# A change to a kernel

A Trainium2 kernel in raw Bass. Each change is traced through the code before it is run; then its result is given, and at the end why.

## The inputs

From the reference program:

~~~python
kernel_name = 'mk_adaln_d1_jaxref_r4_0bc225'
~~~

The reference program's inputs, by name, type and shape:

~~~text
L0_attn_x: float32 [8, 2048, 256]
L0_attn_w_qkv: float32 [256, 1536]
L0_attn_b_qkv: float32 [1536]
L0_attn_w_fc: float32 [512, 256]
L0_attn_b_fc: float32 [256]
L0_attn_gamma: float32 [256]
L0_attn_beta: float32 [256]
L0_ffn_W_r: float32 [256, 256]
L0_ffn_W_k: float32 [256, 256]
L0_ffn_W_v: float32 [256, 256]
L0_ffn_mu_r: float32 [256]
L0_ffn_mu_k: float32 [256]
L0_c: float32 [8, 256]
L0_wmod: float32 [256, 1536]
~~~

## The kernel

This version passes the check below. Parts that the changes do not touch are left out, as marked.

~~~python
from contextlib import ExitStack
import concourse.bass as bass
from concourse import mybir
F32 = mybir.dt.float32
F32R = mybir.dt.float32r
ALU = mybir.AluOpType
ACT = mybir.ActivationFunctionType
AX = mybir.AxisListType.X
P = 128
def adaln_block(nc, x, w_qkv, b_qkv, w_fc, b_fc, gamma, beta, w_r, w_k, w_v, mu_r, mu_k, c, wmod, out):
    B, L, D = x.shape
    HD = w_fc.shape[0]
    DX = 64
    H = HD // DX
    KD = D // P
    NP = H // 2
    CT = 512
    CH = L // CT
    NT = CT // P
    LAST = D - 1
    QK = 2 * HD
    SM_SCALE = float(DX) ** -0.5
    EPS_LN, EPS_ATT = 1e-5, 1e-6
    assert (KD, NP, NT, CH) == (2, 4, 4, 4)
    x_v = x.rearrange("b (j t p) d -> b j p t d", p=P, t=NT)
    out_v = out.rearrange("b (j t p) d -> b j p t d", p=P, t=NT)
    with ExitStack() as ctx:
        def sb(name, shape):
            return ctx.enter_context(nc.sbuf_tensor(name, shape, F32))
        def part(name, shape):
            return ctx.enter_context(nc.sbuf_tensor(name, shape, F32R))
        def bank(name):
            return ctx.enter_context(nc.psum_tensor(name, [P, 512], F32))
        def sem(name):
            return ctx.enter_context(nc.semaphore(name))
        gram = bank("gram")
        tr = [bank(f"tr{h}") for h in range(KD)]
        att = [bank(f"att{q}") for q in range(2)]
        work = [bank(f"work{w}") for w in range(3)]
        def r_banks(alone):
            return (att[0], att[1]) if alone else (work[2], work[0])
        def k_banks(alone):
            return (gram, work[2]) if alone else (work[1], work[2])
        def att_banks(j, alone):
            return tr if alone and j == 1 else att
        ident = sb("ident", [P, P])
        ident_c = sb("ident_c", [P, KD, D])
        last_c = sb("last_c", [P, D])
        neg_half, half, quarter, minus_one, eps_att = (
            sb(n, [P, NT]) for n in ("neg_half", "half", "quarter", "minus_one", "eps_att"))
        wqkv_sb = sb("wqkv_sb", [P, KD, 3 * HD])
        wqk_last = sb("wqk_last", [P, QK])
        bv_col = sb("bv_col", [P, NP])
        wfc_c = sb("wfc_c", [P, NP, D])
        w_r_t = sb("w_r_t", [P, KD, D])
        w_k_t = sb("w_k_t", [P, KD, D])
        w_v_t = sb("w_v_t", [P, KD, D])
        mu_col = sb("mu_col", [P, 2, KD])
        wv_t = sb("wv_t", [P, NP, D])
        th_c = sb("th_c", [P, KD * B])
        silu_u = sb("silu_u", [P, KD * B])
        silu = sb("silu", [P, KD * B])
        mod_col = sb("mod_col", [P, 8, B])
        vb_col = sb("vb_col", [P, NP, B])
        col8 = sb("col8", [B, 2])
        fc_mean = sb("fc_mean", [P, NP])
        scratch = nc.dram_tensor("row_scratch", [B, 5 * D + QK], F32)
        rows = sb("rows", [P, 4, D])
        g_row = sb("g_row", [P, D])
        mod_now = sb("mod_now", [P, 4])
        wvf_hi = part("wvf_hi", [P, KD, D])
        wvf_lo = part("wvf_lo", [P, KD, D])
        d_now = sb("d_now", [P, KD])
        neg_d = sb("neg_d", [P, 1])
        wqk_aug = sb("wqk_aug", [P, KD, QK])
        wv_aug = sb("wv_aug", [P, NP, D])
        res = sb("res", [P, KD, D])
        g_sb = sb("g_sb", [P, KD, D])
        gq = sb("gq", [P, KD, HD])
        s_max = sb("s_max", [P, NP])
        s_dif = sb("s_dif", [P, NP, DX])
        s_exp = sb("s_exp", [P, NP, DX])
        s_sum = sb("s_sum", [P, NP])
        s_inv = sb("s_inv", [P, NP])
        attn = sb("attn", [P, NP, P])
        m_sb = sb("m_sb", [P, KD, D])
        x_in = sb("x_in", [P, CH, NT, D])
        z = sb("z", [P, 2, NT, D])
        z_t = sb("z_t", [P, CH, KD, CT])
        st_a = sb("st_a", [P, CH, NT, 6])
        ag_a = sb("ag_a", [P, CH, 8, NT])
        ssq = sb("ssq", [P, 2, NT])
        sq = sb("sq", [P, NT, D])
        ve_o = sb("ve_o", [P, 2, NT])
        rs_o = sb("rs_o", [P, 2, NT])
        t_buf = sb("t_buf", [P, NT, D])
        x2 = sb("x2", [P, CH, NT, D])
        st_2 = sb("st_2", [P, 2, NT, 6])
        ag_2 = sb("ag_2", [P, 2, 8, NT])
        z2 = sb("z2", [P, NT, D])
        h2t = sb("h2t", [P, KD, 1 + L])
        mx = sb("mx", [P, 2, 2, KD, CT])
        xr, xk = mx[:, 0], mx[:, 1]
        k_hi, k_lo = (part(n, [P, 2, KD, CT]) for n in ("k_hi", "k_lo"))
        y = sb("y", [P, 2, NT, D])
        dif = t_buf[:].rearrange("p t d -> p (t d)").rearrange("p (k n) -> p k n", k=KD)
        pv_t = gq[:].rearrange("p m (n d) -> p (m n) d", d=D)
        def y_buf(j, alone):
            return x_in[:, j] if alone else y[:, j % 2]
        def k_split(j):
            return k_hi[:, j % 2], k_lo[:, j % 2]
        def o_banks(j, alone):
            return att if alone and j == CH - 1 else work[0:2]
        def mixed(j, alone):
            return (z_t[:, 2 * j - CH], z_t[:, 2 * j - CH + 1]) if alone and j >= CH // 2 else (xr[:, j % 2], xk[:, j % 2])
        wmod_sb = h2t[:, :, 1:1 + 6 * D]
        w_ffn = y[:].rearrange("p s t d -> p (s t d)")[:, 0:3 * KD * D].rearrange(
            "p (n k d) -> p n k d", n=3, k=KD)
        NR = 5 * D + QK
        CB, CA, QB, GB = 0, D, 2 * D, 2 * D + QK
        room8 = mx[0:B].rearrange("p m s k n -> p (m s k n)")
        row8 = room8[:, 0:NR]
        tmp8 = room8[:, NR:NR + 4 * D].rearrange("p (n d) -> p n d", n=4)
        bqk8 = z2[0:B].rearrange("p t d -> p (t d)")
        c_sb, gamma8, beta8, bfc8 = (t_buf[0:B, n] for n in range(4))
        ident_ready = sem("ident_ready")
        const_ready = sem("const_ready")
        pool_step = sem("pool_step")
        c_loaded = sem("c_loaded")
# ... lines 130 to 174 left out
        score_done = sem("score_done")
        sm_step = sem("sm_step")
        s_dif_ready = sem("s_dif_ready")
        exp_done = sem("exp_done")
        attn_ready = sem("attn_ready")
        pv_done = sem("pv_done")
        pv_ready = sem("pv_ready")
        m_done = sem("m_done")
        m_ready = sem("m_ready")
        x_loaded = [sem(f"x_loaded{j}") for j in range(CH)]
        st_a_done = sem("st_a_done")
        ag_a_step = sem("ag_a_step")
        rs_a_ready = sem("rs_a_ready")
        z_ready = sem("z_ready")
        z_turned = sem("z_turned")
        z_used = sem("z_used")
        z_t_ready = sem("z_t_ready")
        x2_rowed = [sem(f"x2_rowed{j}") for j in range(CH)]
        x2_filled = [sem(f"x2_filled{j}") for j in range(CH)]
        att_done = sem("att_done")
        ssq_ready = sem("ssq_ready")
        ve_o_done = sem("ve_o_done")
        rs_o_ready = sem("rs_o_ready")
        t_done = sem("t_done")
        x2_ready = sem("x2_ready")
        st_2_done = sem("st_2_done")
        ag_2_step = sem("ag_2_step")
        rs_2_step = sem("rs_2_step")
        rs_2_ready = sem("rs_2_ready")
        z2_ready = sem("z2_ready")
        z2_turned = sem("z2_turned")
        h2_ready = sem("h2_ready")
        dif_done = sem("dif_done")
        xk_mixed = sem("xk_mixed")
        xr_mixed = sem("xr_mixed")
        k_done = sem("k_done")
        k_pos_ready = sem("k_pos_ready")
        k_sq_ready = sem("k_sq_ready")
        k_hi_ready = sem("k_hi_ready")
        k_lo_ready = sem("k_lo_ready")
        r_done = sem("r_done")
        th_ready = sem("th_ready")
        o_done = sem("o_done")
        ro_ready = sem("ro_ready")
        x2_stored = [sem(f"x2_stored{j}") for j in range(CH)]
        y_end_stored = sem("y_end_stored")
        y_end_ready = sem("y_end_ready")
        y_stored = [sem(f"y_stored{s}") for s in range(2)]
        def wait_past(eng, semaphore, count):
            if not isinstance(count, int) or count > 0:
                eng.wait_ge(semaphore, count)
        block = ctx.enter_context(nc.Block())
        @block.sync
        def _(sp):
            def load_x(b, j):
                sp.dma_start(x_in[:, j], x_v[b, j]).then_inc(x_loaded[j], 16)
            def load_ca_row(b):
                src = scratch[b, CA:CA + D].partition_broadcast(P)
                sp.dma_start(rows[:, 3], src).then_inc(ca_loaded, 16)
            def load_edges(b):
                sp.dma_start(wqk_aug[P - 1:P, KD - 1, :], scratch[b, QB:QB + QK].unsqueeze(0)).then_inc(edge_loaded, 16)
                sp.dma_start(res[P - 1:P, KD - 1, :], scratch[b, CB:CB + D].unsqueeze(0)).then_inc(edge_loaded, 16)
            def load_gates(b):
                src = scratch[b, GB:GB + 2 * D].partition_broadcast(P)
                sp.dma_start(rows[:, 0:2].rearrange("p r d -> p (r d)"), src).then_inc(gates_loaded, 16)
            def load_gb(b):
                src = scratch[b, GB + 2 * D:NR].partition_broadcast(P)
                sp.dma_start(rows[:, 2], src).then_inc(gb_loaded, 16)
            def next_x(b, j):
                sp.wait_ge(z_ready, CH * (b - 1) + j + 1)
                load_x(b, j)
            def next_ca(b):
                sp.wait_ge(m_ready, b)
                sp.wait_ge(wv_ready, b)
                load_ca_row(b)
                load_edges(b)
            def next_gates(b):
                for j in range(CH):
                    sp.wait_ge(x2_rowed[j], 16 * b)
                sp.wait_ge(now_step, 3 * b - 2)
                load_gates(b)
            def next_gb(b):
                sp.wait_ge(now_ready, b)
                load_gb(b)
            def store_x2(b, j):
                sp.wait_ge(x2_ready, CH * b + j + 1)
                sp.dma_start(out_v[b, j], x2[:, j]).then_inc(x2_stored[j], 16)
            def row_x2(b, j):
                sp.dma_start(x2[:, j], rows[:, 1].unsqueeze(1).to_broadcast([P, NT, D])).then_inc(x2_rowed[j], 16)
            def renew_x2(b, j):
                sp.wait_ge(gates_loaded, 16 * (b + 1))
                sp.wait_ge(x2_stored[j], 16 * b)
                sp.wait_ge(z2_ready, CH * (b - 1) + j + 1)
                row_x2(b, j)
            def row_steps(b, far):
                next_gates(b + 1)
                if far:
                    next_x(b + 2, 0)
                    next_x(b + 2, 1)
                store_x2(b, 0)
                renew_x2(b + 1, 0)
                if far:
                    next_x(b + 2, 2)
                store_x2(b, 1)
                renew_x2(b + 1, 1)
                next_gb(b + 1)
                if far:
                    next_x(b + 2, 3)
                store_x2(b, 2)
                renew_x2(b + 1, 2)
                store_x2(b, 3)
                renew_x2(b + 1, 3)
                if far:
                    next_ca(b + 2)
# ... lines 289 to 316 left out
            row_steps(0, True)
            with sp.Fori(1, B - 2) as b:
                row_steps(b, True)
            row_steps(B - 2, False)
            for j in range(CH - 1):
                store_x2(B - 1, j)
            for q in range(2):
                half = slice(2 * q, 2 * q + 2)
                sp.wait_ge(y_end_ready, q + 1)
                sp.dma_start(out_v[B - 1, CH - 1, :, half], y_buf(CH - 1, True)[:, half]).then_inc(y_end_stored, 16)
            sp.wait_ge(y_stored[0], 16 * B * CH // 2)
            sp.wait_ge(y_stored[1], 16 * (B * CH // 2 - 1))
            sp.wait_ge(y_end_stored, 32)
        @block.gpsimd
        def _(pool):
            def build_constants():
                nc.gpsimd.memset(ident[:], 0.0).then_inc(pool_step, 1)
                nc.gpsimd.memset(ident_c[:], -1.0 / D).then_inc(pool_step, 1)
                nc.gpsimd.memset(last_c[:], -1.0 / D).then_inc(pool_step, 1)
                pool.wait_ge(pool_step, 3)
                nc.gpsimd.affine_select(out=ident[:], in_=ident[:], compare_op=ALU.not_equal, fill=1.0, base=0,
                                        pattern=[[-1, P]], channel_multiplier=1).then_inc(ident_ready, 1)
                nc.gpsimd.affine_select(out=ident_c[:], in_=ident_c[:], compare_op=ALU.not_equal, fill=1.0 - 1.0 / D,
                                        base=0, pattern=[[P, KD], [-1, D]], channel_multiplier=1).then_inc(const_ready, 1)
                nc.gpsimd.memset(last_c[:, LAST:D], 1.0 - 1.0 / D).then_inc(const_ready, 1)
                nc.gpsimd.memset(half[:], 0.5).then_inc(const_ready, 1)
                nc.gpsimd.memset(minus_one[:], -1.0).then_inc(const_ready, 1)
                nc.gpsimd.memset(quarter[:], 0.25).then_inc(const_ready, 1)
                nc.gpsimd.memset(eps_att[:], EPS_ATT).then_inc(const_ready, 1)
                nc.gpsimd.memset(neg_half[:], -0.5).then_inc(const_ready, 1)
                nc.gpsimd.memset(attn[:], 0.0).then_inc(const_ready, 1)
                nc.gpsimd.memset(h2t[:, :, 0:1], 0.0).then_inc(const_ready, 1)
                nc.gpsimd.memset(z[:, :, :, LAST:D], 1.0).then_inc(const_ready, 1)
                pool.wait_ge(const_ready, 10)
            def layernorm_factors(i, st, ag, st_done, ag_step, ready, eps):
                pool.wait_ge(st_done, i + 1)
                nc.gpsimd.tensor_tensor(ag[:, 0], st[:, :, 1], st[:, :, 4], ALU.add)
                nc.gpsimd.tensor_tensor(ag[:, 1], st[:, :, 1], st[:, :, 4], ALU.subtract)
                nc.gpsimd.tensor_tensor(ag[:, 2], st[:, :, 2], st[:, :, 5], ALU.add).then_inc(ag_step, 1)
                pool.wait_ge(ag_step, 4 * i + 1)
                nc.gpsimd.tensor_tensor(ag[:, 3], ag[:, 0], half[:], ALU.mult)
                nc.gpsimd.tensor_tensor(ag[:, 4], ag[:, 1], ag[:, 1], ALU.mult)
                nc.gpsimd.tensor_scalar(ag[:, 5], ag[:, 2], 1.0 / D, eps, ALU.mult, ALU.add).then_inc(ag_step, 1)
                pool.wait_ge(ag_step, 4 * i + 2)
                nc.gpsimd.tensor_tensor(ag[:, 4], ag[:, 4], quarter[:], ALU.mult).then_inc(ag_step, 1)
                pool.wait_ge(ag_step, 4 * i + 3)
                nc.gpsimd.tensor_tensor(ag[:, 6], ag[:, 4], ag[:, 5], ALU.add).then_inc(ag_step, 1)
                pool.wait_ge(ag_step, 4 * i + 4)
                nc.gpsimd.tensor_tensor(ag[:, 7], ag[:, 6], neg_half[:], ALU.pow).then_inc(ready, 1)
            def rstd_a(b, j):
                layernorm_factors(CH * b + j, st_a[:, j], ag_a[:, j], st_a_done, ag_a_step, rs_a_ready, EPS_LN)
            def rstd_2(b, j):
                i, ag = CH * b + j, ag_2[:, j % 2]
                layernorm_factors(i, st_2[:, j % 2], ag, st_2_done, ag_2_step, rs_2_step, EPS_LN)
                nc.gpsimd.tensor_tensor(ag[:, 0], ag[:, 3], minus_one[:], ALU.mult).then_inc(rs_2_step, 1)
                pool.wait_ge(rs_2_step, 2 * i + 2)
                nc.gpsimd.tensor_tensor(ag[:, 1], ag[:, 0], ag[:, 7], ALU.mult).then_inc(rs_2_ready, 1)
            def rstd_o(b, j):
                i, s = CH * b + j, j % 2
                pool.wait_ge(ssq_ready, i + 1)
                nc.gpsimd.tensor_tensor(ve_o[:, s], ssq[:, s], eps_att[:], ALU.add).then_inc(ve_o_done, 1)
                pool.wait_ge(ve_o_done, i + 1)
                nc.gpsimd.tensor_tensor(rs_o[:, s], ve_o[:, s], neg_half[:], ALU.pow).then_inc(rs_o_ready, 1)
            def fill_x2(b, j):
                pool.wait_ge(x2_rowed[j], 16 * (b + 1))
                nc.gpsimd.dma_start(x2[:, j], x_v[b, j], accum_op=ALU.add).then_inc(x2_filled[j], 16)
            def prep_wv(b):
                centre_wv(b)
                bias_wv(b)
            def centre_wv(b):
                pool.wait_ge(ca_loaded, 16 * (b + 1))
                wait_past(pool, m_ready, b)
                nc.gpsimd.tensor_tensor(wv_aug[:], wv_t[:], rows[:, 3].unsqueeze(1).to_broadcast([P, NP, D]),
                                        ALU.mult).then_inc(wv_step, 1)
                pool.wait_ge(wv_step, 2 * b + 1)
                nc.gpsimd.tensor_tensor(wv_aug[:, :, 0:LAST], wv_aug[:, :, 0:LAST],
                                        wv_aug[:, :, LAST:D].to_broadcast([P, NP, LAST]), ALU.subtract).then_inc(wv_step, 1)
            def bias_wv(b):
                pool.wait_ge(wv_step, 2 * b + 2)
                pool.wait_ge(vb_ready, 1)
                nc.gpsimd.tensor_copy(wv_aug[:, :, LAST], vb_col[:, :, b]).then_inc(wv_ready, 1)
            def add_y(b, j, alone=False):
                i = CH * b + j
                pool.wait_ge(ro_ready, 2 * i + 2)
                pool.wait_ge(x2_stored[j], 16 * (b + 1))
                nc.gpsimd.dma_start(out_v[b, j], y_buf(j, alone), accum_op=ALU.add).then_inc(y_stored[j % 2], 16)
            def row_steps(b, first, far):
                n = b + 1
                rstd_o(b, 0)
                if not first:
                    add_y(b - 1, 2)
                    fill_x2(b, 2)
                rstd_2(b, 0)
                if first:
                    rstd_o(b, 1)
                    rstd_a(n, 2)
                    rstd_2(b, 1)
                    rstd_o(b, 2)
                    rstd_a(n, 3)
                else:
                    prep_wv(n)
                    rstd_o(b, 1)
                    rstd_2(b, 1)
                    rstd_o(b, 2)
                    add_y(b - 1, 3)
                    fill_x2(b, 3)
                rstd_2(b, 2)
                rstd_o(b, 3)
                if first:
                    prep_wv(n)
                add_y(b, 0)
                fill_x2(n, 0)
                rstd_2(b, 3)
                if far:
                    rstd_a(n + 1, 0)
                    rstd_a(n + 1, 1)
                add_y(b, 1)
                fill_x2(n, 1)
                if far:
                    rstd_a(n + 1, 2)
                    rstd_a(n + 1, 3)
            def last_row(b):
                rstd_o(b, 0)
# ... lines 440 to 454 left out
            for j in range(CH):
                rstd_a(0, j)
            pool.wait_ge(w_copied, 2)
            pool.wait_ge(row8_b_ready, 1)
            centre_wv(0)
            rstd_a(1, 0)
            rstd_a(1, 1)
            bias_wv(0)
            for j in range(CH):
                fill_x2(0, j)
            row_steps(0, True, True)
            with pool.Fori(1, B - 2) as b:
                row_steps(b, False, True)
            row_steps(B - 2, False, False)
            last_row(B - 1)
        @block.scalar
        def _(act):
            def load_weights():
                act.dma_start(bqk8, b_qkv[0:QK].partition_broadcast(B)).then_inc(bias_loaded, 16)
                act.dma_start(bfc8, b_fc.partition_broadcast(B)).then_inc(bias_loaded, 16)
# ... lines 475 to 486 left out
            def tanh_c():
                act.wait_ge(c_turned, 1)
                nc.scalar.activation(th_c[:], work[0][:, 0:KD * B], ACT.Tanh, scale=0.5).then_inc(c_tanh, 1)
            def copy_weights(first, dsts):
                for n, (dst, src) in enumerate(dsts):
                    act.wait_ge(w_turned, first + n + 1)
                    nc.scalar.activation(dst.rearrange("p a d -> p (a d)"), src[:], ACT.Copy).then_inc(w_copied, 1)
            def copy_z_t(b, j):
                i = CH * b + j
                for h in range(KD):
                    act.wait_ge(z_turned, 2 * i + h + 1)
                    nc.scalar.activation(z_t[:, j, h], tr[h][:], ACT.Copy).then_inc(z_t_ready, 1)
            def copy_gram(b):
                act.wait_ge(z_used, CH * (b + 1))
                nc.scalar.activation(g_sb[:, 0], gram[:, 0:D], ACT.Copy)
                nc.scalar.activation(g_sb[:, 1, P:D], gram[:, D:D + P], ACT.Copy).then_inc(g_up_ready, 1)
            def copy_gram_low(b):
                act.wait_ge(gram_turned, b + 1)
                nc.scalar.activation(g_sb[:, 1, 0:P], gram[:, D + P:2 * D], ACT.Copy).then_inc(g_ready, 1)
            def copy_gq(b):
                for m in range(KD):
                    act.wait_ge(gq_done, 2 * b + m + 1)
                    nc.scalar.activation(gq[:, m], att[m][:], ACT.Copy).then_inc(gq_ready, 1)
            def exps(b):
                act.wait_ge(s_dif_ready, b + 1)
                nc.scalar.activation(s_exp[:], s_dif[:], ACT.Exp, scale=SM_SCALE).then_inc(exp_done, 1)
            def copy_pv(b):
                for g in range(2):
                    act.wait_ge(pv_done, 2 * b + g + 1)
                    nc.scalar.activation(pv_t[:, 2 * g:2 * g + 2].rearrange("p n d -> p (n d)"), att[g][:],
                                         ACT.Copy).then_inc(pv_ready, 1)
            def squares(b, j, alone=False):
                i, s = CH * b + j, j % 2
                wait_past(act, ssq_ready, i)
                for t in range(NT):
                    if t % 2 == 0:
                        act.wait_ge(att_done, 2 * i + t // 2 + 1)
                    ins = nc.scalar.activation(sq[:, t], att_banks(j, alone)[t // 2][:, (t % 2) * D:(t % 2 + 1) * D], ACT.Square,
                                               scale=float(D) ** -0.5, accum_out=ssq[:, s, t:t + 1])
                ins.then_inc(ssq_ready, 1)
            def copy_h2(b, j):
                i = CH * b + j
                for h in range(KD):
                    act.wait_ge(z2_turned, 2 * i + h + 1)
                    nc.scalar.activation(h2t[:, h, 1 + j * CT:1 + (j + 1) * CT], tr[h][:], ACT.Identity,
                                         bias=mod_now[:, h:h + 1], scale=mod_now[:, 2 + h:3 + h]).then_inc(h2_ready, 1)
            def take_r(b, j, alone=False):
                i, y_j = CH * b + j, y_buf(j, alone)
                if not alone:
                    wait_past(act, y_stored[j % 2], 16 * (2 * b + j // 2))
                for q in range(2):
                    act.wait_ge(r_done, 2 * i + q + 1)
                    nc.scalar.activation(y_j[:, 2 * q:2 * q + 2].rearrange("p t d -> p (t d)"), r_banks(alone)[q][:],
                                         ACT.Tanh, scale=0.5).then_inc(th_ready, 1)
            def take_k(b, j, alone=False, halves=(0, 1)):
                i = CH * b + j
                for h in halves:
                    k = k_banks(alone)[h]
                    act.wait_ge(k_done, 2 * i + h + 1)
                    nc.scalar.activation(k[:], k[:], ACT.Relu).then_inc(k_pos_ready, 1)
                    act.wait_ge(k_pos_ready, 2 * i + h + 1)
                    nc.scalar.activation(k[:], k[:], ACT.Square).then_inc(k_sq_ready, 1)
                    act.wait_ge(k_sq_ready, 2 * i + h + 1)
                    nc.scalar.activation(k_split(j)[0][:, h], k[:], ACT.Copy).then_inc(k_hi_ready, 1)
            def prep_base_qk(b):
                act.wait_ge(prep_step, 2 * b + 2)
                for k in range(KD):
                    n = P if k < KD - 1 else P - 1
                    nc.scalar.activation(wqk_aug[0:n, k], wqk_last[0:n], ACT.Copy, scale=neg_d[0:n])
                    ins = nc.scalar.activation(res[0:n, k], ident_c[0:n, k], ACT.Copy, scale=d_now[0:n, k:k + 1])
                ins.then_inc(prep_base, 1)
            def make_z2(b, j):
                i, s = CH * b + j, j % 2
                act.wait_ge(rs_2_ready, i + 1)
                for t in range(NT):
                    ins = nc.scalar.activation(z2[:, t], x2[:, j, t], ACT.Identity, bias=ag_2[:, s, 1, t:t + 1],
                                               scale=ag_2[:, s, 7, t:t + 1])
                ins.then_inc(z2_ready, 1)
            def row_steps(b, first):
                n = b + 1
                squares(b, 0)
                copy_z_t(n, 0)
                prep_base_qk(n)
                if first:
                    squares(b, 1)
                    copy_z_t(n, 1)
                    make_z2(b, 0)
                else:
                    take_r(b - 1, 3)
                    take_k(b - 1, 3)
                    make_z2(b, 0)
                    squares(b, 1)
                    copy_z_t(n, 1)
                copy_h2(b, 0)
                squares(b, 2)
                copy_z_t(n, 2)
                take_r(b, 0)
                make_z2(b, 1)
                take_k(b, 0)
                copy_h2(b, 1)
                squares(b, 3)
                make_z2(b, 2)
                copy_z_t(n, 3)
                copy_gram(n)
                copy_gram_low(n)
                copy_h2(b, 2)
                take_r(b, 1)
                take_k(b, 1)
                copy_gq(n)
                make_z2(b, 3)
                exps(n)
                take_r(b, 2)
                take_k(b, 2, halves=(0,))
                copy_pv(n)
                take_k(b, 2, halves=(1,))
                copy_h2(b, 3)
# ... lines 603 to 647 left out
        def _(dve):
            def make_silu():
                dve.wait_ge(c_tanh, 1)
                nc.vector.scalar_tensor_tensor(silu_u[:], th_c[:], 1.0, work[0][:, 0:KD * B], ALU.add,
                                               ALU.mult).then_inc(row8_step, 1)
                dve.wait_ge(row8_step, 1)
                nc.vector.tensor_scalar(silu[:], silu_u[:], 0.5, None, ALU.mult).then_inc(silu_ready, 1)
            def take_mod_col(half, done, bank):
                dve.wait_ge(done, 1)
                flat = mod_col[:].rearrange("p m b -> p (m b)")
                w = KD * B
                for m, add in ((2 * half, 0.0), (2 * half + 1, 1.0)):
                    ins = nc.vector.tensor_scalar(flat[:, m * w:(m + 1) * w], bank[:, m * w:(m + 1) * w], add, None, ALU.add)
                ins.then_inc(mod_col_ready, 1)
            def rows_a():
                centred = row8[:, CB:CB + D]
                dve.wait_ge(rows_a_done, 1)
                dve.wait_ge(bias_loaded, 16 * 2)
                nc.vector.tensor_scalar(row8[:, CA:CA + D], work[0][0:B, D:2 * D], 1.0, None, ALU.add)
                nc.vector.scalar_tensor_tensor(centred, work[0][0:B, 0:D], 0.0, bfc8, ALU.add, ALU.add,
                                               accum_out=col8[:, 0:1]).then_inc(row8_a_read, 1)
                dve.wait_ge(row8_a_read, 1)
                nc.vector.tensor_scalar(col8[:, 1:2], col8[:, 0:1], 1.0 / D, None, ALU.mult).then_inc(row8_step, 1)
                dve.wait_ge(row8_step, 2)
                nc.vector.tensor_scalar(centred, centred, col8[:, 1:2], None,
                                        ALU.subtract).then_inc(row8_ca_ready, 1)
            def rows_bias():
                dve.wait_ge(bias_done, 1)
                for g in range(2):
                    ins = nc.vector.tensor_tensor(row8[:, QB + g * HD:QB + (g + 1) * HD], work[1 + g][0:B, :],
                                                  bqk8[:, g * HD:(g + 1) * HD], ALU.add)
                ins.then_inc(row8_a_ready, 1)
            def take_vb():
                dve.wait_ge(vb_done, 1)
                dve.wait_ge(small_loaded, 16 * 5)
                for p in range(NP):
                    ins = nc.vector.tensor_scalar(vb_col[:, p], work[1][:, p * B:(p + 1) * B], bv_col[:, p:p + 1], None, ALU.add)
                ins.then_inc(vb_ready, 1)
            def rows_b():
# ... lines 687 to 689 left out
                for n in range(2):
                    src, size, sign = work[0][0:B, n * D:(n + 1) * D], tmp8[:, 2 * n], tmp8[:, 2 * n + 1]
                    nc.vector.tensor_scalar(sign, src, -1.0, None, ALU.mult).then_inc(row8_step, 1)
                    dve.wait_ge(row8_step, steps + 1)
                    nc.vector.tensor_tensor(size, sign, src, ALU.max).then_inc(row8_step, 1)
                    dve.wait_ge(row8_step, steps + 2)
                    nc.vector.tensor_scalar(sign, src, 0.0, 2.0, ALU.is_ge, ALU.mult).then_inc(row8_step, 1)
                    nc.vector.tensor_scalar(size, size, 0.25, None, ALU.max).then_inc(row8_step, 1)
                    dve.wait_ge(row8_step, steps + 4)
                    nc.vector.scalar_tensor_tensor(size, sign, -1.0, size, ALU.add, ALU.mult).then_inc(row8_step, 1)
                    dve.wait_ge(row8_step, steps + 5)
                    steps += 5
                nc.vector.tensor_tensor(row8[:, GB:GB + D], tmp8[:, 0], gamma8, ALU.mult)
                nc.vector.tensor_tensor(row8[:, GB + D:GB + 2 * D], tmp8[:, 0], beta8, ALU.mult)
                nc.vector.tensor_scalar(row8[:, GB + 2 * D:NR], tmp8[:, 2], 0.5, None, ALU.mult).then_inc(row8_b_ready, 1)
            def centre_fc():
                dve.wait_ge(wfc_loaded, 16)
                nc.vector.tensor_reduce(fc_mean[:], wfc_c[:], AX, ALU.add).then_inc(fc_step, 1)
                dve.wait_ge(fc_step, 1)
                nc.vector.tensor_scalar(fc_mean[:], fc_mean[:], 1.0 / D, None, ALU.mult).then_inc(fc_step, 1)
                dve.wait_ge(fc_step, 2)
                for p in range(NP):
                    ins = nc.vector.tensor_scalar(wfc_c[:, p], wfc_c[:, p], fc_mean[:, p:p + 1], None, ALU.subtract)
                ins.then_inc(fc_ready, 1)
            def stats_a(b, j):
                i = CH * b + j
                dve.wait_ge(x_loaded[j], 16 * (b + 1))
                for t in range(NT):
                    ins = nc.vector.bn_stats(st_a[:, j, t], x_in[:, j, t])
                ins.then_inc(st_a_done, 1)
            def make_z(b, j, first=False):
                i = CH * b + j
                dve.wait_ge(rs_a_ready, i + 1)
                if not (first and j < 2):
                    dve.wait_ge(z_used, i - 1)
                for t in range(NT):
                    ins = nc.vector.tensor_scalar(z[:, j % 2, t, 0:LAST], x_in[:, j, t, 0:LAST], ag_a[:, j, 3, t:t + 1],
                                                  ag_a[:, j, 7, t:t + 1], ALU.subtract, ALU.mult)
                ins.then_inc(z_ready, 1)
            def make_x2(b, j, mixes=None, alone=False):
                i, s = CH * b + j, j % 2
                wait_past(dve, xk_mixed, CH * b + (max(j - 1, 0) if mixes is None else mixes))
                dve.wait_ge(rs_o_ready, i + 1)
                for t in range(NT):
                    ins = nc.vector.scalar_tensor_tensor(t_buf[:, t], att_banks(j, alone)[t // 2][:, (t % 2) * D:(t % 2 + 1) * D],
                                                         rs_o[:, s, t:t + 1], g_row[:], ALU.mult, ALU.mult)
                ins.then_inc(t_done, 1)
                dve.wait_ge(t_done, i + 1)
                dve.wait_ge(x2_filled[j], 16 * (b + 1))
                nc.vector.tensor_tensor(x2[:, j], t_buf[:], x2[:, j], ALU.add).then_inc(x2_ready, 1)
            def stats_2(b, j):
                i, s = CH * b + j, j % 2
                dve.wait_ge(x2_ready, i + 1)
                for t in range(NT):
                    ins = nc.vector.bn_stats(st_2[:, s, t], x2[:, j, t])
                ins.then_inc(st_2_done, 1)
            def mix(b, j, made=None, alone=False):
                i = CH * b + j
                if not alone:
                    wait_past(dve, r_done, 2 * i - 2)
                    wait_past(dve, k_done, 2 * i - 2)
                wait_past(dve, xk_mixed, i)
                dve.wait_ge(x2_ready, CH * b + (min(j + 2, CH) if made is None else made))
                dve.wait_ge(h2_ready, 2 * i + 2)
                prev = h2t[:, :, j * CT:(j + 1) * CT]
                nc.vector.tensor_tensor(dif, h2t[:, :, 1 + j * CT:1 + (j + 1) * CT], prev, ALU.subtract).then_inc(dif_done, 1)
                dve.wait_ge(dif_done, i + 1)
                for n, (dst, ready) in enumerate(zip(mixed(j, alone), (xr_mixed, xk_mixed))):
                    for h in range(KD):
                        ins = nc.vector.scalar_tensor_tensor(dst[:, h], dif[:, h], mu_col[:, n, h:h + 1], prev[:, h],
                                                             ALU.mult, ALU.add)
                    ins.then_inc(ready, 1)
            def low_k(b, j, alone=False):
                i = CH * b + j
                for h in range(KD):
                    dve.wait_ge(k_hi_ready, 2 * i + h + 1)
                    hi, lo = k_split(j)
                    nc.vector.tensor_tensor(lo[:, h], k_banks(alone)[h][:], hi[:, h].bitcast(F32), ALU.subtract).then_inc(k_lo_ready, 1)
            def gate_o(b, j, alone=False, add=False):
                i, y_j = CH * b + j, y_buf(j, alone)
                dve.wait_ge(th_ready, 2 * i + 2)
                for q in range(2):
                    dve.wait_ge(o_done, 2 * i + q + 1)
                    half = y_j[:, 2 * q:2 * q + 2].rearrange("p t d -> p (t d)")
                    nc.vector.scalar_tensor_tensor(half, half, 1.0, o_banks(j, alone)[q][:], ALU.add, ALU.mult).then_inc(ro_ready, 1)
                    if add:
                        dve.wait_ge(ro_ready, 2 * i + q + 1)
                        nc.vector.tensor_tensor(half, half, x2[:, j, 2 * q:2 * q + 2].rearrange("p t d -> p (t d)"),
                                                ALU.add).then_inc(y_end_ready, 1)
            def take_g(b):
                dve.wait_ge(gates_loaded, 16 * (b + 1))
                nc.vector.tensor_copy(g_row[:], rows[:, 0])
                nc.vector.tensor_copy(mod_now[:], mod_col[:, 4:8, b]).then_inc(now_step, 1)
                dve.wait_ge(now_step, 3 * b + 1)
            def take_wvf(b, alone=False):
# ... lines 785 to 789 left out
                nc.vector.tensor_tensor(wvf, w_v_t[:], rows[:, 2].unsqueeze(1).to_broadcast([P, KD, D]),
                                        ALU.mult).then_inc(now_step, 1)
                dve.wait_ge(now_step, 3 * b + 2)
                nc.vector.tensor_copy(wvf_hi[:], wvf).then_inc(now_step, 1)
# ... lines 794 to 796 left out
            def prep_now(b):
                dve.wait_ge(ca_loaded, 16 * (b + 1))
                nc.vector.tensor_scalar(neg_d[:], rows[:, 3, LAST:D], -1.0, None, ALU.mult).then_inc(prep_step, 1)
                nc.vector.tensor_copy(d_now[:], mod_col[:, 2:4, b]).then_inc(prep_step, 1)
            def prep_qk(b):
                dve.wait_ge(prep_base, b + 1)
                for k in range(KD):
                    n = P if k < KD - 1 else P - 1
                    nc.vector.scalar_tensor_tensor(wqk_aug[0:n, k], wqkv_sb[0:n, k, 0:QK], d_now[0:n, k:k + 1],
                                                   wqk_aug[0:n, k], ALU.mult, ALU.add)
                    ins = nc.vector.scalar_tensor_tensor(res[0:n, k], last_c[0:n], neg_d[0:n], res[0:n, k],
                                                         ALU.mult, ALU.add)
                ins.then_inc(qk_ready, 1)
            def softmax_dif(b):
# ... lines 811 to 822 left out
            def softmax_norm(b):
                dve.wait_ge(exp_done, b + 1)
                nc.vector.tensor_reduce(s_sum[:], s_exp[:], AX, ALU.add).then_inc(sm_step, 1)
                dve.wait_ge(sm_step, 4 * b + 3)
                nc.vector.reciprocal(s_inv[:], s_sum[:]).then_inc(sm_step, 1)
                dve.wait_ge(sm_step, 4 * b + 4)
                for g in range(2):
                    lo = g * DX
                    ins = nc.vector.tensor_tensor(attn[lo:lo + DX, :, lo:lo + DX], s_exp[lo:lo + DX],
                                                  s_inv[lo:lo + DX].unsqueeze(2).to_broadcast([DX, NP, DX]), ALU.mult)
                ins.then_inc(attn_ready, 1)
            def make_m(b):
                dve.wait_ge(m_done, b + 1)
                dve.wait_ge(edge_loaded, 32 * (b + 1))
                nc.vector.tensor_tensor(m_sb[:].rearrange("p k d -> p (k d)"), gram[:],
                                        res[:].rearrange("p k d -> p (k d)"), ALU.add).then_inc(m_ready, 1)
            def row_steps(b, first, far):
                n = b + 1
                take_g(b)
                prep_now(n)
                make_x2(b, 0)
                stats_2(b, 0)
                if first:
                    stats_a(n, 2)
                    stats_a(n, 3)
                    make_x2(b, 1)
                    stats_2(b, 1)
                    make_z(n, 2)
                else:
                    prep_qk(n)
                    low_k(b - 1, 3)
                    make_z(n, 2)
                    make_x2(b, 1)
                    stats_2(b, 1)
                mix(b, 0)
                if first:
                    prep_qk(n)
                else:
                    gate_o(b - 1, 3)
                take_wvf(b)
                make_x2(b, 2)
                stats_2(b, 2)
                low_k(b, 0)
                make_z(n, 3)
                mix(b, 1)
                gate_o(b, 0)
                make_x2(b, 3)
                mix(b, 2)
                low_k(b, 1)
                stats_2(b, 3)
                if far:
                    stats_a(n + 1, 0)
                gate_o(b, 1)
                softmax_dif(n)
                if far:
                    stats_a(n + 1, 1)
                softmax_norm(n)
                if far:
                    make_z(n + 1, 0)
                    make_z(n + 1, 1)
                    stats_a(n + 1, 2)
                low_k(b, 2)
                make_m(n)
                mix(b, 3)
                if far:
                    stats_a(n + 1, 3)
                gate_o(b, 2)
            def last_row(b):
                take_g(b)
                make_x2(b, 0)
                stats_2(b, 0)
                make_x2(b, 1, mixes=0, alone=True)
                stats_2(b, 1)
                low_k(b - 1, 3)
                make_x2(b, 2, mixes=0, alone=True)
                mix(b, 0, made=3)
                gate_o(b - 1, 3)
                stats_2(b, 2)
                mix(b, 1, made=3)
                make_x2(b, 3, mixes=2, alone=True)
                take_wvf(b, alone=True)
                low_k(b, 0)
                stats_2(b, 3)
                mix(b, 2, alone=True)
                gate_o(b, 0)
                low_k(b, 1, alone=True)
                mix(b, 3, alone=True)
                gate_o(b, 1, alone=True)
                low_k(b, 2, alone=True)
                low_k(b, 3, alone=True)
                gate_o(b, 2, alone=True)
                gate_o(b, 3, alone=True, add=True)
            make_silu()
            stats_a(0, 0)
            stats_a(0, 1)
            rows_a()
            dve.wait_ge(const_ready, 10)
            make_z(0, 0, first=True)
            take_mod_col(0, mod_a_done, att[0])
            stats_a(0, 2)
            make_z(0, 1, first=True)
            stats_a(0, 3)
            make_z(0, 2, first=True)
            rows_bias()
            prep_now(0)
            make_z(0, 3, first=True)
            dve.wait_ge(wqkv_loaded, 16)
            prep_qk(0)
            rows_b()
            centre_fc()
            stats_a(1, 0)
            stats_a(1, 1)
            softmax_dif(0)
            take_vb()
            softmax_norm(0)
            make_z(1, 0)
            make_z(1, 1)
            take_mod_col(1, mod_b_done, work[2])
            make_m(0)
            dve.wait_ge(mod_col_ready, 2)
            dve.wait_ge(w_copied, 5)
            row_steps(0, True, True)
            with dve.Fori(1, B - 2) as b:
# ... lines 946 to 949 left out
        def _(pe):
            mm = nc.tensor.matmul
            def mm3(dst, parts, start, stop):
                s_hi, s_lo, m_hi, m_lo = parts
                mm(dst, s_hi, m_lo, start=start, stop=False)
                mm(dst, s_hi, m_hi, start=False, stop=False)
                return mm(dst, s_lo, m_hi, start=False, stop=stop)
            def warm(n):
                for _ in range(n):
                    nc.tensor.transpose(gram[:, 0:P], ident[:], ident[:])
            def turn_c():
                pe.wait_ge(ident_ready, 1)
                warm(8)
                pe.wait_ge(c_loaded, 16)
                for k in range(KD):
                    ins = nc.tensor.transpose(work[0][:, k * B:(k + 1) * B], c_sb[:, k * P:(k + 1) * P], ident[0:B, 0:B])
                ins.then_inc(c_turned, 1)
                warm(22)
            def mod_columns(half, bank):
                for n in range(4):
                    m = 6 * half + n
                    for k in range(KD):
                        ins = mm(bank[:, (4 * half + n) * B:(4 * half + n + 1) * B], wmod_sb[:, k, m * P:(m + 1) * P],
                                 silu[:, k * B:(k + 1) * B], start=(k == 0), stop=(k == KD - 1))
                return ins
# ... lines 975 to 990 left out
            def bias_v():
                pe.wait_ge(row8_a_ready, 1)
                for p in range(NP):
                    for k in range(KD):
                        ins = mm(work[1][:, p * B:(p + 1) * B], wqkv_sb[:, k, QK + p * P:QK + (p + 1) * P], mod_col[:, k, :],
                                 start=(k == 0), stop=(k == KD - 1))
                ins.then_inc(vb_done, 1)
# ... lines 998 to 1005 left out
            def mod_b_columns():
                pe.wait_ge(row8_a_ready, 1)
                mod_columns(1, work[2]).then_inc(mod_b_done, 1)
# ... lines 1009 to 1027 left out
            def turn_and_gram(b, j, first=False):
# ... lines 1029 to 1036 left out
                for h in range(KD):
                    for t in range(NT):
                        ins = nc.tensor.transpose(tr[h][:, t * P:(t + 1) * P], z[:, j % 2, t, h * P:(h + 1) * P], ident[:])
                    ins.then_inc(z_turned, 1)
                if j == 0 and not first:
                    pe.wait_ge(m_ready, b)
                for t in range(NT):
                    for k in range(KD):
                        ins = mm(gram[:, k * D:(k + 1) * D - k * P], z[:, j % 2, t, k * P:(k + 1) * P], z[:, j % 2, t, k * P:D],
                                 start=(j == 0 and t == 0 and k == 0), stop=(j == CH - 1 and t == NT - 1),
                                 skip_group_check=True)
                ins.then_inc(z_used, 1)
# ... lines 1049 to 1064 left out
            def turn_z2(b, j, last=False):
# ... lines 1066 to 1073 left out
                for h in range(KD):
                    for t in range(NT):
                        ins = nc.tensor.transpose(tr[h][:, t * P:(t + 1) * P], z2[:, t, h * P:(h + 1) * P], ident[:])
                    ins.then_inc(z2_turned, 1)
            def ffn_r(b, j, alone=False):
# ... lines 1079 to 1123 left out
            def turn_gram(b):
                pe.wait_ge(g_up_ready, b + 1)
                nc.tensor.transpose(gram[:, D + P:2 * D], g_sb[:, 0, P:D], ident[:]).then_inc(gram_turned, 1)
# ... lines 1127 to 1144 left out
            def wv_attn(b):
                pe.wait_ge(attn_ready, b + 1)
                pe.wait_ge(wv_ready, b + 1)
                for p in range(NP):
                    ins = mm(att[p // 2][:, (p % 2) * D:(p % 2 + 1) * D], attn[:, p], wv_aug[:, p], start=True, stop=True)
                    if p % 2:
                        ins.then_inc(pv_done, 1)
            def make_m(b):
                pe.wait_ge(pv_ready, 2 * b + 2)
                for k in range(KD):
                    for p in range(NP):
                        ins = mm(gram[:, k * D:(k + 1) * D], pv_t[:, p, k * P:(k + 1) * P], wfc_c[:, p], start=(p == 0), stop=(p == NP - 1))
                ins.then_inc(m_done, 1)
            def row_steps(b, first):
                n = b + 1
                attention(b, 0)
                turn_and_gram(n, 0)
                if not first:
                    ffn_r(b - 1, 3)
                    ffn_k(b - 1, 3)
                attention(b, 1)
                if not first:
                    ffn_out(b - 1, 3)
                turn_and_gram(n, 1)
                turn_z2(b, 0)
                attention(b, 2)
                turn_and_gram(n, 2)
                ffn_r(b, 0)
                ffn_k(b, 0)
                turn_z2(b, 1)
                attention(b, 3)
                ffn_out(b, 0)
                turn_and_gram(n, 3)
                turn_z2(b, 2)
                turn_gram(n)
                ffn_r(b, 1)
                ffn_k(b, 1)
                gram_q(n)
                ffn_out(b, 1)
                scores(n)
                ffn_r(b, 2)
                ffn_k(b, 2)
                wv_attn(n)
                turn_z2(b, 3)
                make_m(n)
                ffn_out(b, 2)
# ... lines 1191 to 1238 left out
_INS = ['L0_attn_x', 'L0_attn_w_qkv', 'L0_attn_b_qkv', 'L0_attn_w_fc', 'L0_attn_b_fc', 'L0_attn_gamma', 'L0_attn_beta',
        'L0_ffn_W_r', 'L0_ffn_W_k', 'L0_ffn_W_v', 'L0_ffn_mu_r', 'L0_ffn_mu_k', 'L0_c', 'L0_wmod']
def kernel(**inputs):
# ... lines 1242 to 1247 left out
    for name in _INS:
        a = _np.ascontiguousarray(inputs[name])
        arrays[f"in_{name}_dram"] = a
        args.append(nc.dram_tensor(f"in_{name}_dram", a.shape, _mybir.dt.from_np(a.dtype), kind="ExternalInput").ap())
    shape = arrays["in_L0_attn_x_dram"].shape
    args.append(nc.dram_tensor("out_0_dram", shape, _mybir.dt.float32, kind="ExternalOutput").ap())
# ... lines 1254 to 1257 left out
~~~

## The check

Each version is built for the chip and then run in the instruction-level simulator with its race detector on. The run must end, and the outputs must be finite and agree with the reference within bounds. A version can fail by a data race, a semaphore race, a deadlock, NaN or inf, wrong values, a read of memory that it has not written, or a refusal by the build. The simulator fills memory that was never written with NaN and refuses most reads of bytes that still belong to an earlier tile.

## Change 1, to the kernel above

~~~diff
--- before.py
+++ after.py
@@ -46,8 +46,7 @@
         ident = sb("ident", [P, P])
         ident_c = sb("ident_c", [P, KD, D])
         last_c = sb("last_c", [P, D])
-        neg_half, half, quarter, minus_one, eps_att = (
-            sb(n, [P, NT]) for n in ("neg_half", "half", "quarter", "minus_one", "eps_att"))
+        neg_half, half, quarter, eps_att = (sb(n, [P, NT]) for n in ("neg_half", "half", "quarter", "eps_att"))
         wqkv_sb = sb("wqkv_sb", [P, KD, 3 * HD])
         wqk_last = sb("wqk_last", [P, QK])
         bv_col = sb("bv_col", [P, NP])
@@ -96,7 +95,11 @@
         t_buf = sb("t_buf", [P, NT, D])
         x2 = sb("x2", [P, CH, NT, D])
         st_2 = sb("st_2", [P, 2, NT, 6])
-        ag_2 = sb("ag_2", [P, 2, 8, NT])
+        ag_2 = sb("ag_2", [P, 2, NT, 2])
+        neg_2 = sb("neg_2", [P, 2, NT])
+        ve_2 = sb("ve_2", [P, 2, NT])
+        rs_2 = sb("rs_2", [P, 2, NT])
+        nm_2 = sb("nm_2", [P, 2, NT])
         z2 = sb("z2", [P, NT, D])
         h2t = sb("h2t", [P, KD, 1 + L])
         mx = sb("mx", [P, 2, 2, KD, CT])
@@ -198,8 +201,9 @@
         t_done = sem("t_done")
         x2_ready = sem("x2_ready")
         st_2_done = sem("st_2_done")
-        ag_2_step = sem("ag_2_step")
-        rs_2_step = sem("rs_2_step")
+        ag_2_done = sem("ag_2_done")
+        rs_2_done = sem("rs_2_done")
+        ve_2_done = sem("ve_2_done")
         rs_2_ready = sem("rs_2_ready")
         z2_ready = sem("z2_ready")
         z2_turned = sem("z2_turned")
@@ -340,37 +344,35 @@
                                         base=0, pattern=[[P, KD], [-1, D]], channel_multiplier=1).then_inc(const_ready, 1)
                 nc.gpsimd.memset(last_c[:, LAST:D], 1.0 - 1.0 / D).then_inc(const_ready, 1)
                 nc.gpsimd.memset(half[:], 0.5).then_inc(const_ready, 1)
-                nc.gpsimd.memset(minus_one[:], -1.0).then_inc(const_ready, 1)
                 nc.gpsimd.memset(quarter[:], 0.25).then_inc(const_ready, 1)
                 nc.gpsimd.memset(eps_att[:], EPS_ATT).then_inc(const_ready, 1)
                 nc.gpsimd.memset(neg_half[:], -0.5).then_inc(const_ready, 1)
                 nc.gpsimd.memset(attn[:], 0.0).then_inc(const_ready, 1)
                 nc.gpsimd.memset(h2t[:, :, 0:1], 0.0).then_inc(const_ready, 1)
                 nc.gpsimd.memset(z[:, :, :, LAST:D], 1.0).then_inc(const_ready, 1)
-                pool.wait_ge(const_ready, 10)
-            def layernorm_factors(i, st, ag, st_done, ag_step, ready, eps):
-                pool.wait_ge(st_done, i + 1)
+                pool.wait_ge(const_ready, 9)
+            def rstd_a(b, j):
+                i, st, ag = CH * b + j, st_a[:, j], ag_a[:, j]
+                pool.wait_ge(st_a_done, i + 1)
                 nc.gpsimd.tensor_tensor(ag[:, 0], st[:, :, 1], st[:, :, 4], ALU.add)
                 nc.gpsimd.tensor_tensor(ag[:, 1], st[:, :, 1], st[:, :, 4], ALU.subtract)
-                nc.gpsimd.tensor_tensor(ag[:, 2], st[:, :, 2], st[:, :, 5], ALU.add).then_inc(ag_step, 1)
-                pool.wait_ge(ag_step, 4 * i + 1)
+                nc.gpsimd.tensor_tensor(ag[:, 2], st[:, :, 2], st[:, :, 5], ALU.add).then_inc(ag_a_step, 1)
+                pool.wait_ge(ag_a_step, 4 * i + 1)
                 nc.gpsimd.tensor_tensor(ag[:, 3], ag[:, 0], half[:], ALU.mult)
                 nc.gpsimd.tensor_tensor(ag[:, 4], ag[:, 1], ag[:, 1], ALU.mult)
-                nc.gpsimd.tensor_scalar(ag[:, 5], ag[:, 2], 1.0 / D, eps, ALU.mult, ALU.add).then_inc(ag_step, 1)
-                pool.wait_ge(ag_step, 4 * i + 2)
-                nc.gpsimd.tensor_tensor(ag[:, 4], ag[:, 4], quarter[:], ALU.mult).then_inc(ag_step, 1)
-                pool.wait_ge(ag_step, 4 * i + 3)
-                nc.gpsimd.tensor_tensor(ag[:, 6], ag[:, 4], ag[:, 5], ALU.add).then_inc(ag_step, 1)
-                pool.wait_ge(ag_step, 4 * i + 4)
-                nc.gpsimd.tensor_tensor(ag[:, 7], ag[:, 6], neg_half[:], ALU.pow).then_inc(ready, 1)
-            def rstd_a(b, j):
-                layernorm_factors(CH * b + j, st_a[:, j], ag_a[:, j], st_a_done, ag_a_step, rs_a_ready, EPS_LN)
+                nc.gpsimd.tensor_scalar(ag[:, 5], ag[:, 2], 1.0 / D, EPS_LN, ALU.mult, ALU.add).then_inc(ag_a_step, 1)
+                pool.wait_ge(ag_a_step, 4 * i + 2)
+                nc.gpsimd.tensor_tensor(ag[:, 4], ag[:, 4], quarter[:], ALU.mult).then_inc(ag_a_step, 1)
+                pool.wait_ge(ag_a_step, 4 * i + 3)
+                nc.gpsimd.tensor_tensor(ag[:, 6], ag[:, 4], ag[:, 5], ALU.add).then_inc(ag_a_step, 1)
+                pool.wait_ge(ag_a_step, 4 * i + 4)
+                nc.gpsimd.tensor_tensor(ag[:, 7], ag[:, 6], neg_half[:], ALU.pow).then_inc(rs_a_ready, 1)
             def rstd_2(b, j):
-                i, ag = CH * b + j, ag_2[:, j % 2]
-                layernorm_factors(i, st_2[:, j % 2], ag, st_2_done, ag_2_step, rs_2_step, EPS_LN)
-                nc.gpsimd.tensor_tensor(ag[:, 0], ag[:, 3], minus_one[:], ALU.mult).then_inc(rs_2_step, 1)
-                pool.wait_ge(rs_2_step, 2 * i + 2)
-                nc.gpsimd.tensor_tensor(ag[:, 1], ag[:, 0], ag[:, 7], ALU.mult).then_inc(rs_2_ready, 1)
+                i, s = CH * b + j, j % 2
+                pool.wait_ge(ve_2_done, i + 1)
+                nc.gpsimd.tensor_tensor(rs_2[:, s], ve_2[:, s], neg_half[:], ALU.pow).then_inc(rs_2_done, 1)
+                pool.wait_ge(rs_2_done, i + 1)
+                nc.gpsimd.tensor_tensor(nm_2[:, s], neg_2[:, s], rs_2[:, s], ALU.mult).then_inc(rs_2_ready, 1)
             def rstd_o(b, j):
                 i, s = CH * b + j, j % 2
                 pool.wait_ge(ssq_ready, i + 1)
@@ -559,8 +561,8 @@
                 i, s = CH * b + j, j % 2
                 act.wait_ge(rs_2_ready, i + 1)
                 for t in range(NT):
-                    ins = nc.scalar.activation(z2[:, t], x2[:, j, t], ACT.Identity, bias=ag_2[:, s, 1, t:t + 1],
-                                               scale=ag_2[:, s, 7, t:t + 1])
+                    ins = nc.scalar.activation(z2[:, t], x2[:, j, t], ACT.Identity, bias=nm_2[:, s, t:t + 1],
+                                               scale=rs_2[:, s, t:t + 1])
                 ins.then_inc(z2_ready, 1)
             def row_steps(b, first):
                 n = b + 1
@@ -743,6 +745,15 @@
                 for t in range(NT):
                     ins = nc.vector.bn_stats(st_2[:, s, t], x2[:, j, t])
                 ins.then_inc(st_2_done, 1)
+                dve.wait_ge(st_2_done, i + 1)
+                wait_past(dve, rs_2_ready, i - 1)
+                nc.vector.tensor_copy(ag_2[:, s, 0, 0:1], st_2[:, s, 0, 0:1])
+                for t in range(NT):
+                    ins = nc.vector.bn_aggr(ag_2[:, s, t], st_2[:, s, t])
+                ins.then_inc(ag_2_done, 1)
+                dve.wait_ge(ag_2_done, i + 1)
+                nc.vector.tensor_scalar(neg_2[:, s], ag_2[:, s, :, 0], -1.0, None, ALU.mult)
+                nc.vector.tensor_scalar(ve_2[:, s], ag_2[:, s, :, 1], EPS_LN, None, ALU.add).then_inc(ve_2_done, 1)
             def mix(b, j, made=None, alone=False):
                 i = CH * b + j
                 if not alone:
@@ -916,7 +927,7 @@
             stats_a(0, 0)
             stats_a(0, 1)
             rows_a()
-            dve.wait_ge(const_ready, 10)
+            dve.wait_ge(const_ready, 9)
             make_z(0, 0, first=True)
             take_mod_col(0, mod_a_done, att[0])
             stats_a(0, 2)
~~~

### Trace

1. The hunks in order:
 - Constants: `minus_one` goes; `neg_half`, `half`, `quarter`, `eps_att` stay as [P, 4].
 - Buffers: `ag_2` becomes [P, 2, NT, 2]; new `neg_2`, `ve_2`, `rs_2`, `nm_2`, each [P, 2, NT].
 - Semaphores: `ag_2_step` and `rs_2_step` go; `ag_2_done`, `rs_2_done`, `ve_2_done` come.
 - Pool constants: one memset goes, and the wait falls from 10 to 9.
 - `layernorm_factors` is folded into `rstd_a` with `ag_a_step`.
 - `rstd_2` becomes a pow and a mult on `rs_2`, `nm_2`.
 - `make_z2` takes bias and scale from `nm_2`, `rs_2`.
 - `stats_2` gains a copy, four `bn_aggr` and two `tensor_scalar`.
 - The vector engine's `const_ready` wait becomes 9.

2. Constant count. The increments left are `ident_c`, `last_c`, `half`, `quarter`, `eps_att`, `neg_half`, `attn`, `h2t`, `z` and the memset of the last column of `last_c`. Naming them precisely: only the second `last_c` memset, at `LAST:D`, increments `const_ready`; the first increments `pool_step`. That gives `ident_c`, `last_c` column, `half`, `quarter`, `eps_att`, `neg_half`, `attn`, `h2t`, `z`: 9. Both printed waits say 9, so neither hangs. `minus_one` has no printed reader left.

3. `rstd_a`. The folded body has the same instructions, the same `4 * i + 1` to `4 * i + 4` thresholds on `ag_a_step`, `EPS_LN` for `eps`, and ends on `rs_a_ready`. It is equivalent to the former call.

4. Arithmetic. `bn_stats` leaves six numbers per t: the old code used 1 and 4 as the means of two halves, 2 and 5 as their sums of squared deviations. The old factors were mean = (m1+m4)/2 and variance = (s2+s5)/D + (m1-m4)²/4. `bn_aggr` of one such group gives mean and variance in two elements, which matches `ag_2[:, s, t]` of size 2. Then `neg_2` = -mean, `ve_2` = variance + eps, `rs_2` = `ve_2`^-0.5, `nm_2` = -mean·rs. `make_z2` computes `rs_2 * x + nm_2`, the same as before. The values agree.

5. Does the new wait in `stats_2` close a cycle? `wait_past(dve, rs_2_ready, i - 1)`: i=0 and i=1 skip it (-1, 0). i=2 needs 1, i.e. `rstd_2(0, 0)` done; `mix(0, 0)` earlier on the same queue already waited for `h2_ready` 2, which needs `make_z2(0, 0)`, which needs `rs_2_ready` 1. i=3 needs 2; `mix(b, 1)` precedes `stats_2(b, 3)`. For b=1, j=0, i=4 needs 3, and `mix(0, 2)` came before. j=1, i=5 needs 4, and `mix(0, 3)` came before. In `last_row`, `stats_2(b, 2)` follows `mix(b, 0)` and `stats_2(b, 3)` follows `mix(b, 1)`. The wait adds nothing that was not already required, so there is no cycle.

6. Pool side. `rstd_2` waits `ve_2_done` i+1, incremented once per `stats_2`, in the same order of j. `rs_2_done` i+1 orders the pow before the mult. `st_2_done` is now waited on only by the vector engine, at i+1 after its own increment. Each semaphore has one incrementing engine, and no count can be met by another engine.

7. Reuse of slots across i and i-2.
 - `neg_2`, `ve_2`: the Pool's reads of i-2 end by `rs_2_ready` i-1, which the vector engine awaits.
 - `ag_2`: its readers at i-2 end in `ve_2_done`, which leads to `rs_2_ready` i-1.
 - `st_2`: its `bn_aggr` readers of i-2 were awaited through `ag_2_done`.
 - `rs_2`, `nm_2`: the scalar engine's reads in `make_z2` of i-2 precede `h2_ready`, which `mix` awaited before `stats_2` of i.
 All are ordered.

8. Reads after writes inside `stats_2`: `dve.wait_ge(st_2_done, i + 1)` precedes the copy and the `bn_aggr` reads. `dve.wait_ge(ag_2_done, i + 1)` precedes the `tensor_scalar` reads. Those two write different buffers, and `ve_2_done` sits on the later one, as `now_step` does in `take_g`. These accesses are closed.

9. Question: what orders the copy against the first `bn_aggr`? `nc.vector.tensor_copy(ag_2[:, s, 0, 0:1], st_2[:, s, 0, 0:1])` writes element 0 of `ag_2[:, s, 0]`. The next instruction at t=0, `nc.vector.bn_aggr(ag_2[:, s, t], st_2[:, s, t])`, writes elements 0 and 1 of the same row. At i=0, s=0, both write the same 4 bytes in each of 128 partitions. The copy has no `then_inc`, and no wait stands between the two. The same happens at i=1 (s=1), at a middle trip and at the last one. Unlike step 7, no semaphore covers it.

10. Does being on one engine suffice? The Trainium skill's vector-engine page says the drain between two ops is a start-to-start gap and not a data-visibility fence, with stale same-engine reads measured; it states no write-after-write guarantee. The kernel itself treats such a pair as needing a wait: `squares` has `wait_past(act, ssq_ready, i)`, which awaits its own earlier activation before `sq` is overwritten, and `mix` has `wait_past(dve, xk_mixed, i)` before rewriting `dif`. The PE's repeated `warm` transposes are another engine, whose matmuls complete in program order, so they give no licence here. The pair in step 9 is two unordered writes to one address.

11. Operands. All new buffers are SBUF fp32, at partition 0, and Pool touches no PSUM. Added space is small: `ag_2` shrinks from 256 to 64 bytes per partition, the four new buffers are 32 bytes each, and `minus_one` frees 16.

12. Weighing. The arithmetic, counts, slot reuse and waits hold. The fault found is the copy and the first `bn_aggr` writing the same element with no completion wait, present from the first `stats_2(0, 0)`. The final value would probably still be `bn_aggr`'s, so a race report is the likely first failure. The doubt is whether two in-order writes of one engine count as ordered. The forecast is a data race on `ag_2`.

Verdict before the run: it fails with a data race (chance of passing: 27 in 100).

### Result

The version failed with a data race.

~~~text
RaceCondition: Single-core race (core 0)
WRITE(ag_2) without proper synchronization with prior op WRITE(ag_2) which is DVE instruction #112, but this WRITE is only synchronized with DVE instructions through #111.
Prior Instruction I-1758 : DVE TensorCopy wait:S[st_2_done]>=1 out=[dt.float32@ag_2_set:[[16, 128], [1, 1]]] in=[dt.float32@st_2_set:[[48, 128], [1, 1]]] 
Current Instruction I-1759 : DVE BNStatsAggregate out=[dt.float32@ag_2_set:[[16, 128], [1, 2]]] in=[dt.float32@st_2_set:[[48, 128], [1, 6]]] 
~~~

## Trying a fix

Step 9 found this fault: I-1758 (DVE #112) is the `tensor_copy`, I-1759 the t=0 `bn_aggr`, synchronized only through #111. Because `bn_aggr` rewrites the copied element and nothing reads it between, removing the added copy cures it; a wait would only preserve a dead write.

~~~diff
--- before.py
+++ after.py
@@ -748,5 +748,4 @@
                 dve.wait_ge(st_2_done, i + 1)
                 wait_past(dve, rs_2_ready, i - 1)
-                nc.vector.tensor_copy(ag_2[:, s, 0, 0:1], st_2[:, s, 0, 0:1])
                 for t in range(NT):
                     ins = nc.vector.bn_aggr(ag_2[:, s, t], st_2[:, s, t])
~~~

Without the copy, the four `bn_aggr` write disjoint pairs of `ag_2`, after `st_2_done` and the `rs_2_ready` wait, and `ag_2_done` orders them before their readers. The copy carried no increment, so no count moves and no space is added. What remains is a second fault hidden behind the first: the new handoff to Pool, or the `bn_aggr` values. Steps 4 to 7 hold on the printed code, so a pass is likely. Chance of passing: 93 in 100.

The patched version passed the check.

The pass confirms that the copy was the fault and that no second fault lay behind it under this check; the patched version was not run on a chip. The patch cures the fault: each element of `ag_2` is written once per pass, by its own `bn_aggr`. It adds no order and gives up only an added copy with no effect on the result. No other printed place needs the same mend.

## Why change 1 failed

The rule comes from the message: two writes by the vector engine to one address need a completion wait or an explicit drain between them, and the order of its queue does not count. Before the change `stats_2` wrote no `ag_2`, and Pool's rewrite of `ag[:, 4]` stood behind a wait on `ag_step`.

Whether a chip is harmed is unclear. The Trainium skill calls the drain between vector ops a start-to-start gap and not a data-visibility fence, measured for reads after writes; `bn_aggr`'s value would likely land last.

The trace in hindsight. The forecast was right, and step 9 decided it. Step 10 supplied the rule, but one phrase there is inexact: "treats such a pair as needing a wait" fits `squares`, while in `mix` the `xk_mixed` wait guards earlier reads of `dif`, whose earlier writes `dif_done` and `t_done` had already ordered, so it is no example of two writes. Step 2's first list names `last_c` twice and so reaches ten; the step corrects itself to 9.

The failing run settles step 12's doubt: the checker does not count two in-order writes of the vector engine as ordered. The patched version keeps the rest of the change, so the waits and slot reuse of steps 5 to 8 stood in the simulator.

To carry over. When a change adds an instruction in front of another on the same vector queue, compare their output bytes as well as their inputs: an overlap needs a completion wait or an explicit drain between them even if the second write makes the first pointless. If it does, and nothing reads the first write in between, drop the first write.
